# A change to a kernel

A Trainium2 kernel in Tile. Each change is traced through the code before it is run; then its result is given, and at the end why.

## The inputs

From the reference program:

~~~python
kernel_name = 'mk_conv_seq_d2_conv_nchw64_685f7f'
~~~

The reference program's inputs, by name, type and shape:

~~~text
x: float32 [32, 64, 56, 56]
L0_conv_W2: float32 [8, 8, 36]
L0_conv_b2: float32 [64]
L0_conv_W3: float32 [8, 8, 120]
L0_conv_b3: float32 [64]
L0_conv_beta2: float32 [1, 64, 1, 1]
L0_conv_beta3: float32 [1, 64, 1, 1]
L1_conv_w_inside: float32 [64, 64, 1, 1]
L1_conv_gamma1: float32 [64]
L1_conv_beta1: float32 [64]
L1_conv_mean1: float32 [64]
L1_conv_var1: float32 [64]
L1_conv_w_dw: float32 [64, 1, 3, 3]
L1_conv_gamma2: float32 [64]
L1_conv_beta2: float32 [64]
L1_conv_mean2: float32 [64]
L1_conv_var2: float32 [64]
~~~

## The kernel

This version passes the check below.

~~~python
from contextlib import ExitStack
import numpy as np
import concourse.bass as bass
import concourse.tile as tile
from concourse import mybir
from concourse._compat import with_exitstack
FP = mybir.dt.float32
AF = mybir.ActivationFunctionType
ALU = mybir.AluOpType
AX = mybir.AxisListType
PSUM = bass.MemoryType.PSUM
G = 8
CPG = 8
C = G * CPG
CRED = C // 2
H = W = 56
N = H * W
CR = 7
CH = CR * W
NCH = N // CH
HALF = NCH // 2
QT = 128
NQ = N // QT
TAIL = N - NQ * QT
DW = 2 * W
BANK = 512
NROT = 6
EXT = CPG + NROT - 1
EPS = 1e-5
CONV3_SCALE = 0.1
STEPS = [
    (0, [0, 2, 4, 5]),
    (1, [0, 2, 4, 1]),
    (2, [0, 2, 4, 5]),
    (3, [0, 2, 4, 1]),
    (4, []),
]
NSLOT = 4
NRND = 5
NPROD = sum(1 + len(bs) for _, bs in STEPS)
PERM = np.array([(h * 4 + gl) * CPG + i for h in range(2) for i in range(CPG) for gl in range(4)])
COLS = ["b2", "beta2_0", "b3", "beta3_0", "gamma2", "beta2", "mean2", "var2"]
ROWS = ["beta2_0", "beta3_0", "gamma1", "beta1", "mean1", "var1"]
@with_exitstack
def tile_poly_conv_attention(
    ctx: ExitStack,
    tc: tile.TileContext,
    x: bass.AP,
    wpoly: bass.AP,
    wi: bass.AP,
    wd: bass.AP,
    cols: bass.AP,
    rows: bass.AP,
    out: bass.AP,
):
    nc = tc.nc
    B = out.shape[0]
    NP = B // 2
    IT = 2 * NQ + 1
    before = {}
    def pin(i):
        i = getattr(i, "ins", i)
        if i.engine in before:
            tc.add_manual_dep(
                i,
                before[i.engine],
                mybir.DependencyInfo(mybir.DependencyClass.NoSync, mybir.DependencyReason.DATA),
                reason="order",
            )
        before[i.engine] = i.name
    class Pinned:
        def __init__(self, eng):
            self.eng = eng
        def __getattr__(self, op):
            f = getattr(self.eng, op)
            def call(*args, **kw):
                i = f(*args, **kw)
                pin(i)
                return i
            return call
    pe, dve, act, pool, sync = map(Pinned, (nc.tensor, nc.vector, nc.scalar, nc.gpsimd, nc.sync))
    const = ctx.enter_context(tc.tile_pool(name="const", bufs=1))
    xp = ctx.enter_context(tc.tile_pool(name="xp", bufs=2))
    prp = ctx.enter_context(tc.tile_pool(name="prp", bufs=21))
    yp = ctx.enter_context(tc.tile_pool(name="yp", bufs=1))
    thp = ctx.enter_context(tc.tile_pool(name="thp", bufs=1))
    gp = ctx.enter_context(tc.tile_pool(name="gp", bufs=2))
    ep = ctx.enter_context(tc.tile_pool(name="ep", bufs=4))
    rp = ctx.enter_context(tc.tile_pool(name="rp", bufs=1))
    sp = ctx.enter_context(tc.tile_pool(name="sp", bufs=5))
    ps = ctx.enter_context(tc.tile_pool(name="ps", bufs=1, space=PSUM))
    pa = ctx.enter_context(tc.tile_pool(name="pa", bufs=1, space=PSUM))
    wq = const.tile([128, NRND, 2, 32], FP, name="wq")
    w4 = const.tile([128, 128], FP, name="w4")
    at = 0
    for s, (_, bs) in enumerate(STEPS):
        for h in range(2) if s < NSLOT else ():
            act.dma_start(
                out=wq[s::NSLOT, :, h, :],
                in_=wpoly[h * 32 : h * 32 + 32, at : at + NRND, h * 32 : h * 32 + 32],
            )
        if s == NSLOT:
            act.dma_start(out=w4, in_=wpoly[:, at, :])
        at += 1 + len(bs)
    colt = const.tile([128, len(COLS)], FP, name="colt")
    wdt = const.tile([128, 9], FP, name="wdt")
    wit = const.tile([128, C], FP, name="wit")
    rowt = const.tile([128, len(ROWS), C], FP, name="rowt")
    act.dma_start(out=rowt, in_=rows.partition_broadcast(128))
    for half in (0, C):
        act.dma_start(out=colt[half : half + C, :], in_=cols)
        act.dma_start(out=wdt[half : half + C, :], in_=wd)
        act.dma_start(out=wit[half : half + C, :], in_=wi)
    tpad = const.tile([128, H + 2, W + 2], FP, name="tpad")
    pool.memset(tpad, 0.0)
    NJ = N // DW // 4
    oneh = const.tile([128, NJ, 32], FP, name="oneh")
    pool.memset(oneh, 0.0)
    pool.memset(oneh[:, :, NJ:], 1.0)
    for j in range(NJ):
        pool.memset(oneh[:, j, j : j + 1], 1.0)
    sel = const.tile([128, NJ, C], FP, name="sel")
    ones = const.tile([128, C], FP, name="ones")
    pool.memset(ones, 1.0)
    pool.memset(sel, 0.0)
    for j in range(NJ):
        act.dma_start(out=sel[j::32, j, :], in_=ones[j::32, :])
    def col(name):
        return colt[:, COLS.index(name) : COLS.index(name) + 1]
    def row(name):
        return rowt[:, ROWS.index(name), :]
    def rsqrt_eps(name, var, n):
        v = const.tile([128, n], FP, name=f"v_{name}")
        dve.tensor_scalar(v, var, EPS, None, ALU.add)
        s = const.tile([128, n], FP, name=f"s_{name}")
        act.activation(s, v, AF.Sqrt)
        r = const.tile([128, n], FP, name=f"r_{name}")
        dve.reciprocal(r, s)
        h = const.tile([128, n], FP, name=f"h_{name}")
        dve.tensor_tensor(h, r, r, ALU.mult)
        dve.tensor_tensor(h, h, v, ALU.mult)
        dve.tensor_scalar(h, h, -0.5, 1.5, ALU.mult, ALU.add)
        dve.tensor_tensor(r, r, h, ALU.mult)
        return r
    b3row = const.tile([128, C], FP, name="b3row")
    dve.tensor_scalar(b3row, row("beta3_0"), CONV3_SCALE, None, ALU.mult)
    for k in range(NRND):
        by = row("beta2_0") if k == 0 else b3row
        w = wq[:, k, :, :].rearrange("p h o -> p (h o)")
        dve.tensor_tensor(w, w, by, ALU.mult)
    for half in (0, C):
        w = w4[:, half : half + C]
        dve.tensor_tensor(w, w, row("beta2_0"), ALU.mult)
    bias0 = const.tile([128, 1], FP, name="bias0")
    dve.tensor_tensor(bias0, col("b3"), col("beta3_0"), ALU.mult)
    dve.tensor_scalar(bias0, bias0, CONV3_SCALE, None, ALU.mult)
    t0 = const.tile([128, 1], FP, name="t0")
    dve.tensor_tensor(t0, col("b2"), col("beta2_0"), ALU.mult)
    dve.tensor_tensor(bias0, bias0, t0, ALU.add)
    s1 = rsqrt_eps("bn1", row("var1"), C)
    dve.tensor_tensor(s1, s1, row("gamma1"), ALU.mult)
    dve.tensor_tensor(wit, wit, s1, ALU.mult)
    bias1 = const.tile([128, C], FP, name="bias1")
    dve.tensor_tensor(bias1, row("mean1"), s1, ALU.mult)
    dve.tensor_tensor(bias1, row("beta1"), bias1, ALU.subtract)
    GQ = BANK // C
    bias1r = const.tile([128, GQ, C], FP, name="bias1r")
    for k in range(GQ):
        dve.tensor_copy(bias1r[:, k, :], bias1)
    s2 = rsqrt_eps("bn2", col("var2"), 1)
    dve.tensor_tensor(s2, s2, col("gamma2"), ALU.mult)
    dve.tensor_scalar(wdt, wdt, s2, W / H, ALU.mult, ALU.mult)
    bias2 = const.tile([128, 1], FP, name="bias2")
    dve.tensor_tensor(bias2, col("mean2"), s2, ALU.mult)
    dve.tensor_tensor(bias2, col("beta2"), bias2, ALU.subtract)
    yt = yp.tile([128, 2, N], FP, name="y")
    ys = [yt[:, p, :] for p in range(2)]
    prods = {}
    LOADS = {
        "0": [(0, 1, 0, 0)],
        "a": [(0, 1, 0, 1)],
        "2": [(0, 1, 2, 0)],
        "4": [(0, 1, 4, 0)],
        "b": [(0, 2, 5, 0), (1, 2, 1, 0)],
    }
    def products(n, c, ks, eng):
        prs = {}
        for k in ks:
            b, h = 2 * n + k // 2, k % 2
            xs = {}
            for name, lanes in LOADS.items():
                t = xp.tile([128, CH], FP, name=f"x{name}_{n}_{c}_{k}", tag=f"x{name}")
                for s0, every, d, grow in lanes:
                    src = bass.AP(
                        x.tensor,
                        ((b * 2 + h) * EXT + d) * 4 * N + c * CH,
                        [[N, 32], [grow * 4 * N, NSLOT // every], [1, CH]],
                    )
                    sync.dma_start(out=t[s0::every, :] if every > 1 else t, in_=src)
                xs[name] = t
            quad = prp.tile([128, CH], FP, name=f"p_{n}_{c}_{k}_0", tag="pr")
            eng.tensor_tensor(quad, xs["0"], xs["a"], ALU.mult)
            mine = [quad]
            for r, of in enumerate(("0", "2", "4", "b")):
                p = prp.tile([128, CH], FP, name=f"p_{n}_{c}_{k}_{r + 1}", tag="pr")
                eng.tensor_tensor(p, quad, xs[of], ALU.mult)
                mine.append(p)
            prs[k] = mine
        xc = xp.tile([128, CH], FP, name=f"xc_{n}_{c}_{ks[0]}", tag="xc")
        x4 = xp.tile([128, CH], FP, name=f"x4_{n}_{c}_{ks[0]}", tag="x4")
        for t, d in ((xc, 0), (x4, 4)):
            for k in ks:
                src = bass.AP(
                    x.tensor, ((4 * n + k) * EXT + d) * 4 * N + c * CH, [[N, 32], [1, CH]]
                )
                sync.dma_start(out=t[k * 32 : k * 32 + 32, :], in_=src)
        at = slice(ks[0] * 32, ks[-1] * 32 + 32)
        p4 = prp.tile([128, CH], FP, name=f"p4_{n}_{c}_{ks[0]}", tag="pr")
        eng.tensor_tensor(p4[at], xc[at], x4[at], ALU.mult)
        prods[n, c, ks] = prs, p4, xc
    def poly(n, c, ks):
        prs, p4, xc = prods.pop((n, c, ks))
        at = slice(ks[0] * 32, ks[-1] * 32 + 32)
        p = ps.tile([128, HALF, BANK], FP, name=f"py_{n}_{c}_{ks[0]}", tag="ps")
        for r in range(NRND + 1):
            for k in ks:
                pe.matmul(
                    out=p[k * 32 : k * 32 + 32, 0, :CH],
                    lhsT=wq[:, r, k % 2, :] if r < NRND else w4[at, k * 32 : k * 32 + 32],
                    rhs=prs[k][r] if r < NRND else p4[at],
                    start=(r == 0),
                    stop=(r == NRND),
                )
        dve.scalar_tensor_tensor(
            ys[n % 2][at, bass.ts(c, CH)], p[at, 0, :CH], bias0[at], xc[at], ALU.add, ALU.add
        )
    ths = {}
    gts = {}
    def load_theta(b):
        y = ys[b // 2 % 2]
        p0 = (b % 2) * C
        th = thp.tile([128, N], FP, name=f"th_{b}", tag=f"th{b % 2}")
        for r in range(4):
            sync.dma_start(out=th[r * 32 : r * 32 + 32, :], in_=y[p0 : p0 + CRED, :])
        ths[b] = th
    def g_step(n, k, images):
        y = ys[n % 2]
        shared = k == NQ // GQ
        p = ps.tile([128, HALF, BANK], FP, name=f"pg_{n}_{k}_{images[0]}", tag="ps")
        for j in images:
            if (n, j) not in gts:
                gts[n, j] = gp.tile([128, NQ, C], FP, name=f"g{j}_{n}", tag=f"g{j}", bufs=1 + j)
            if shared and (n, 2) not in gts:
                gts[n, 2] = gp.tile([128, C], FP, name=f"gx_{n}", tag="gx")
        for q in range(1 if shared else GQ):
            for j in images:
                k0 = (k * GQ + q) * QT
                o0, m = (j * C, TAIL) if shared else (0, QT)
                pe.matmul(
                    out=p[o0 : o0 + m, j, q * C : (q + 1) * C],
                    lhsT=y[j * C : j * C + C, k0 : k0 + m],
                    rhs=wit[j * C : j * C + C, :],
                    start=True,
                    stop=True,
                )
        dsts = []
        for j in images:
            if shared:
                at = slice(j * C, j * C + C)
                src, dst, by = p[at, j, :C], gts[n, 2][at, :], bias1[at, :]
            else:
                dst = gts[n, j][:, k * GQ : (k + 1) * GQ, :].rearrange("p q c -> p (q c)")
                src, by = p[:, j, :], bias1r.rearrange("p q c -> p (q c)")
            dve.tensor_tensor(dst, src, by, ALU.add)
            dsts.append(dst)
        for dst in dsts:
            dve.tensor_scalar(dst, dst, 0.0, 6.0, ALU.max, ALU.min)
    def tile_at(t):
        n, r = divmod(t, IT)
        return n, (0 if r < NQ else 2 if r == NQ else 1), r % (NQ + 1)
    es = {}
    stats = {}
    avs = {}
    def scores(t, half):
        n, kind, q = tile_at(t)
        if half == 0:
            es[t] = ep.tile([128, N], FP, name=f"e_{t}", tag="e")
            mx = sp.tile([128, 2], FP, name=f"mx_{t}", tag="mx")
            nm = sp.tile([128, 1], FP, name=f"nm_{t}", tag="nm")
            z = sp.tile([128, 1], FP, name=f"z_{t}", tag="z")
            rz = sp.tile([128, 1], FP, name=f"rz_{t}", tag="rz")
            stats[t] = mx, nm, z, rz
        p = ps.tile([128, HALF, BANK], FP, name=f"ps_{t}_{half}", tag="ps")
        for j in range(HALF):
            r = j * 32
            c = half * HALF + j
            for i in (0, 1) if kind == 2 else (kind,):
                th = ths[2 * n + i][r : r + CRED, :]
                o0, k0, m = (i * C, NQ * QT, TAIL) if kind == 2 else (0, q * QT, QT)
                pe.matmul(
                    out=p[o0 : o0 + m, j, :CH],
                    lhsT=th[:, k0 : k0 + m],
                    rhs=th[:, bass.ts(c, CH)],
                    start=True,
                    stop=True,
                )
        e = es[t][:, half * HALF * CH : (half + 1) * HALF * CH]
        dve.tensor_scalar(
            e.rearrange("p (j c) -> p j c", c=CH), p[:, :, :CH], 1.0, None, ALU.mult, ALU.max,
            accum_out=stats[t][0][:, half : half + 1],
        )
    def first_softmax(t):
        mx, nm, z, _ = stats[t]
        dve.tensor_reduce(nm, mx, AX.X, ALU.max, negate=True)
        act.activation(es[t], es[t], AF.Exp, bias=nm, scale=1.0, accum_out=z)
    def second_softmax(t):
        _, _, z, rz = stats.pop(t)
        dve.reciprocal(rz, z)
        act.activation(es[t], es[t], AF.Exp, scale=rz)
    def attend(t, b, part):
        n, kind, q = tile_at(t)
        e = es[t]
        rows_ = slice((b % 2) * C, (b % 2) * C + C) if kind == 2 else slice(0, 128)
        g = gts[n, kind][rows_, :] if kind == 2 else gts[n, kind][:, q, :]
        first = kind == b % 2 == 0 and q == 0 or kind == 2 and b % 2 == 1
        last = kind == 2 and b % 2 == 0 or kind == b % 2 == 1 and q == NQ - 1
        if first and part == 0:
            avs[b] = pa.tile([128, HALF, BANK], FP, name=f"av_{b}", tag="av")
        av = avs[b]
        for k in (0, 1, 2) if part == 0 else (3,):
            for j in range(4):
                c = 2 * k + j // 2
                pe.matmul(
                    out=av[j * 32 : j * 32 + 32, k, :CH],
                    lhsT=g[:, (j % 2) * 32 : (j % 2) * 32 + 32],
                    rhs=e[rows_, bass.ts(c, CH)],
                    start=first,
                    stop=last,
                    skip_group_check=True,
                )
        if part == 0:
            return
        for j in range(NJ):
            for s in range(4):
                pe.matmul(
                    out=av[s * 32 : s * 32 + 32, HALF - 1, CH : CH + DW],
                    lhsT=oneh[rows_, j, :],
                    rhs=e[rows_, bass.ts(NJ * s + j, DW)],
                    start=False,
                    stop=last and j == NJ - 1,
                    skip_group_check=True,
                )
    nums = {}
    def take(b):
        av = avs.pop(b)
        rd = rp.tile([128, DW], FP, name=f"rd_{b}", tag="rd")
        dve.reciprocal(rd, av[:, HALF - 1, CH : CH + DW])
        num = rp.tile([128, HALF, CH], FP, name=f"num_{b}", tag="num")
        dve.tensor_copy(num, av[:, :, :CH])
        nums[b] = rd, num
    def normalise(b):
        rd, num = nums.pop(b)
        o0 = (b % 2) * C
        pd = ps.tile([128, HALF, BANK], FP, name=f"pd_{b}", tag="ps")
        for j in range(NJ):
            r = 2 * j
            pieces = [(r, 2)] if r + 1 != CR else [(r, 1), (r + 1, 1)]
            for r, nr in pieces:
                hf, at, fr = r // CR, r % CR * W, (r - 2 * j) * W
                for k in range(HALF):
                    pe.matmul(
                        out=pd[hf * C : hf * C + C, k, at : at + nr * W],
                        lhsT=sel[k * 32 : k * 32 + 32, j, :],
                        rhs=rd[k * 32 : k * 32 + 32, fr : fr + nr * W],
                        start=True,
                        stop=True,
                    )
        for hf in range(2):
            at = slice(hf * C, hf * C + C)
            dst = tpad[o0 : o0 + C, 1 : 1 + H, 1 : 1 + W].rearrange(
                "p (k u r) w -> p u k r w", u=2, r=CR
            )[:, hf]
            dve.tensor_tensor(
                dst,
                num[at].rearrange("p k (r w) -> p k r w", w=W),
                pd[at, :, :CH].rearrange("p k (r w) -> p k r w", w=W),
                ALU.mult,
            )
    NB = 4
    BR = H // NB
    def conv_step(n, k):
        b, k = divmod(k, 9)
        y = ys[n % 2][:, bass.ts(b, BR * W)]
        yr = y.rearrange("p (r w) -> p r w", w=W)
        dy, dx = divmod(k, 3)
        if k == 0:
            dve.tensor_scalar(y, y, bias2, None, ALU.add)
        dve.scalar_tensor_tensor(
            yr,
            tpad[:, b * BR + dy : b * BR + dy + BR, dx : dx + W],
            wdt[:, k : k + 1],
            yr,
            ALU.mult,
            ALU.add,
        )
        if k == 8:
            sync.dma_start(
                out=out[2 * n : 2 * n + 2].rearrange("b c n -> (b c) n")[:, bass.ts(b, BR * W)],
                in_=y,
            )
    beside = {}
    def put(t, place, what):
        beside.setdefault((t, place), []).append(what)
    def run(t, place):
        for f in beside.pop((t, place), []):
            f()
    LAG = 3
    ALL = (0, 1, 2, 3)
    NG = NQ // GQ + 1
    last = NP * IT
    def put_poly(n, ks, steps, eng):
        for c, t in enumerate(steps):
            put(steps[c - 1] if c else t - 4, "loads", lambda c=c: products(n, c, ks, eng))
            put(t, "end", lambda c=c: poly(n, c, ks))
    for c in range(NCH):
        put(-1, "end", lambda c=c: products(0, c, (0, 1), dve))
        put(-1, "end", lambda c=c: poly(0, c, (0, 1)))
    put(-1, "end", lambda: load_theta(0))
    put(-1, "end", lambda: g_step(0, 0, (0,)))
    for k in range(1, NG):
        put(k, "end", lambda k=k: g_step(0, k, (0,)))
    for c in range(NCH):
        put(0 if c < 2 else 2 * c, "loads", lambda c=c: products(0, c, (2, 3), pool))
        put(2 * c + 3, "end", lambda c=c: poly(0, c, (2, 3)))
    put(18, "end", lambda: load_theta(1))
    for k in range(NG):
        put(18 + k, "end", lambda k=k: g_step(0, k, (1,)))
    for n in range(NP):
        base = n * IT
        if n:
            put(base + 2, "loads", lambda n=n: load_theta(2 * n + 1))
        for k in range(36):
            put(base + IT + LAG + 2 + k // 2, "gap", lambda n=n, k=k: conv_step(n, k))
        if n + 1 < NP:
            first, apart = (20, 3.7) if n == 0 else (10, 4.7)
            steps = [base + int(first + apart * c) for c in range(NCH)]
            put_poly(n + 1, ALL, steps, pool)
            put(steps[-1], "end", lambda n=n: load_theta(2 * n + 2))
            for k in range(NG):
                put(steps[-1] + 1 + k, "end", lambda n=n, k=k: g_step(n + 1, k, (0, 1)))
    run(-1, "end")
    pending = []
    t = 0
    while t < last + LAG or beside or pending:
        u = t - LAG
        new, old = t < last, 0 <= u < last
        todo = []
        if old:
            n, kind, q = tile_at(u)
            todo = [2 * n, 2 * n + 1] if kind == 2 else [2 * n + kind]
        run(t, "loads")
        if new:
            scores(t, 0)
        run(t, "gap")
        if old:
            attend(u, todo[0], 0)
        if new:
            scores(t, 1)
            first_softmax(t)
        if 0 <= t - 1 < last:
            second_softmax(t - 1)
        if old:
            attend(u, todo[0], 1)
        if pending:
            normalise(pending.pop())
        if old and (kind == 2 or kind == 1 and q == NQ - 1):
            take(todo[0])
            pending.append(todo[0])
        if len(todo) == 2:
            attend(u, todo[1], 0)
            attend(u, todo[1], 1)
        if old:
            del es[u]
        run(t, "end")
        t += 1
def _poly_weights(w2, w3):
    i2, j2 = np.triu_indices(CPG)
    at2 = {ij: k for k, ij in enumerate(zip(i2.tolist(), j2.tolist()))}
    t3 = [(i, j, k) for i in range(CPG) for j in range(i, CPG) for k in range(j, CPG)]
    at3 = {ijk: k for k, ijk in enumerate(t3)}
    wts = np.zeros((2, 2, CPG, 4, NPROD, 2, 2, CPG, 4), np.float32)
    seen = set()
    p = 0
    def place(w, at, p, offsets):
        for i in range(CPG):
            m = tuple(sorted((i + o) % CPG for o in offsets))
            if m in seen:
                continue
            seen.add(m)
            for img in range(2):
                for g in range(G):
                    h, gl = divmod(g, 4)
                    wts[img, h, i, gl, p, img, h, :, gl] = w[g, :, at[m]]
    for a, bs in STEPS:
        place(w2, at2, p, (0, a))
        for k, b in enumerate(bs):
            place(w3, at3, p + 1 + k, (0, a, b))
        p += 1 + len(bs)
    assert len(seen) == len(at2) + len(at3)
    return wts.reshape(128, NPROD, 128)
def kernel(**inputs):
    import concourse.bacc as _bacc
    from concourse.bass_utils import run_bass_kernel_spmd as _run
    a = {k: np.asarray(v) for k, v in inputs.items()}
    B = a["x"].shape[0]
    xg = a["x"].reshape(B, 2, 4, CPG, N).transpose(0, 1, 3, 2, 4)
    xg = np.concatenate([xg, xg[:, :, : EXT - CPG]], axis=2).reshape(B, 2, EXT * 4, N)
    vec = {
        "b2": a["L0_conv_b2"],
        "b3": a["L0_conv_b3"],
        "beta2_0": a["L0_conv_beta2"].reshape(C),
        "beta3_0": a["L0_conv_beta3"].reshape(C),
        **{k: a[f"L1_conv_{k}"] for k in ("gamma1", "beta1", "mean1", "var1")},
        **{k: a[f"L1_conv_{k}"] for k in ("gamma2", "beta2", "mean2", "var2")},
    }
    vec = {k: v[PERM] for k, v in vec.items()}
    arrays = {
        "x": xg,
        "wpoly": _poly_weights(a["L0_conv_W2"], a["L0_conv_W3"]),
        "wi": a["L1_conv_w_inside"].reshape(C, C)[PERM][:, PERM].T,
        "wd": a["L1_conv_w_dw"].reshape(C, 9)[PERM],
        "cols": np.stack([vec[k] for k in COLS], axis=1),
        "rows": np.stack([vec[k] for k in ROWS], axis=0),
    }
    arrays = {f"in_{k}_dram": np.ascontiguousarray(v) for k, v in arrays.items()}
    nc = _bacc.Bacc("TRN2", target_bir_lowering=False, num_devices=1)
    args = [
        nc.dram_tensor(k, v.shape, mybir.dt.from_np(v.dtype), kind="ExternalInput").ap()
        for k, v in arrays.items()
    ]
    args.append(nc.dram_tensor("out_0_dram", (B, C, N), FP, kind="ExternalOutput").ap())
    with tile.TileContext(nc) as tc:
        tile_poly_conv_attention(tc, *args)
    r = _run(nc, [arrays], core_ids=[0])
    got = r.results[0]["out_0_dram"]
    res = np.empty_like(got)
    res[:, PERM] = got
    return res.reshape(B, C, H, W)
~~~

## The check

Each version is built for the chip and then run in the instruction-level simulator with its race detector on. The run must end, and the outputs must be finite and agree with the reference within bounds. A version can fail by a data race, a semaphore race, a deadlock, NaN or inf, wrong values, a read of memory that it has not written, or a refusal by the build. The simulator fills memory that was never written with NaN and refuses most reads of bytes that still belong to an earlier tile. Tile gives a tile its slot at its first write; tiles of one tag take their slots in the order in which the code first writes them, while other ready work may be reordered; a deadlock over slots is found when the kernel is built.

## Change 1, to the kernel above

~~~diff
--- before.py
+++ after.py
@@ -15,15 +15,19 @@
 CRED = C // 2
 H = W = 56
 N = H * W
-CR = 7
-CH = CR * W
+CH = 7 * W
 NCH = N // CH
 HALF = NCH // 2
 QT = 128
 NQ = N // QT
 TAIL = N - NQ * QT
-DW = 2 * W
 BANK = 512
+NK = 3
+LEFT = N // 2 - NK * BANK
+DW = 128
+AUX = LEFT + DW
+PCH = BANK - AUX
+PCS = [(p, min(PCH, N - p)) for p in range(0, N, PCH)]
 NROT = 6
 EXT = CPG + NROT - 1
 EPS = 1e-5
@@ -81,15 +85,17 @@
     pe, dve, act, pool, sync = map(Pinned, (nc.tensor, nc.vector, nc.scalar, nc.gpsimd, nc.sync))
     const = ctx.enter_context(tc.tile_pool(name="const", bufs=1))
     xp = ctx.enter_context(tc.tile_pool(name="xp", bufs=2))
-    prp = ctx.enter_context(tc.tile_pool(name="prp", bufs=21))
+    prp = ctx.enter_context(tc.tile_pool(name="prp", bufs=8))
     yp = ctx.enter_context(tc.tile_pool(name="yp", bufs=1))
     thp = ctx.enter_context(tc.tile_pool(name="thp", bufs=1))
     gp = ctx.enter_context(tc.tile_pool(name="gp", bufs=2))
     ep = ctx.enter_context(tc.tile_pool(name="ep", bufs=4))
     rp = ctx.enter_context(tc.tile_pool(name="rp", bufs=1))
     sp = ctx.enter_context(tc.tile_pool(name="sp", bufs=5))
+    dram = ctx.enter_context(tc.tile_pool(name="dram", bufs=2, space=bass.MemoryType.DRAM))
     ps = ctx.enter_context(tc.tile_pool(name="ps", bufs=1, space=PSUM))
     pa = ctx.enter_context(tc.tile_pool(name="pa", bufs=1, space=PSUM))
+    px = ctx.enter_context(tc.tile_pool(name="px", bufs=1, space=PSUM))
     wq = const.tile([128, NRND, 2, 32], FP, name="wq")
     w4 = const.tile([128, 128], FP, name="w4")
     at = 0
@@ -104,27 +110,24 @@
         at += 1 + len(bs)
     colt = const.tile([128, len(COLS)], FP, name="colt")
     wdt = const.tile([128, 9], FP, name="wdt")
-    wit = const.tile([128, C], FP, name="wit")
+    wit = const.tile([128, 2, C], FP, name="wit")
     rowt = const.tile([128, len(ROWS), C], FP, name="rowt")
     act.dma_start(out=rowt, in_=rows.partition_broadcast(128))
-    for half in (0, C):
+    pool.memset(wit, 0.0)
+    for j in range(2):
+        half = j * C
         act.dma_start(out=colt[half : half + C, :], in_=cols)
         act.dma_start(out=wdt[half : half + C, :], in_=wd)
-        act.dma_start(out=wit[half : half + C, :], in_=wi)
-    tpad = const.tile([128, H + 2, W + 2], FP, name="tpad")
-    pool.memset(tpad, 0.0)
-    NJ = N // DW // 4
-    oneh = const.tile([128, NJ, 32], FP, name="oneh")
+        act.dma_start(out=wit[half : half + C, j, :], in_=wi)
+    NS = N // DW // 4
+    oneh = const.tile([128, NS + 1, 32], FP, name="oneh")
     pool.memset(oneh, 0.0)
-    pool.memset(oneh[:, :, NJ:], 1.0)
-    for j in range(NJ):
+    pool.memset(oneh[:, :, NS + 1 :], 1.0)
+    for j in range(NS + 1):
         pool.memset(oneh[:, j, j : j + 1], 1.0)
-    sel = const.tile([128, NJ, C], FP, name="sel")
-    ones = const.tile([128, C], FP, name="ones")
-    pool.memset(ones, 1.0)
-    pool.memset(sel, 0.0)
-    for j in range(NJ):
-        act.dma_start(out=sel[j::32, j, :], in_=ones[j::32, :])
+    ax = px.tile([128, BANK], FP, name="ax")
+    dve.memset(ax, 0.0)
+    tt = const.tile([128, N], FP, name="tt")
     def col(name):
         return colt[:, COLS.index(name) : COLS.index(name) + 1]
     def row(name):
@@ -159,13 +162,13 @@
     dve.tensor_tensor(bias0, bias0, t0, ALU.add)
     s1 = rsqrt_eps("bn1", row("var1"), C)
     dve.tensor_tensor(s1, s1, row("gamma1"), ALU.mult)
-    dve.tensor_tensor(wit, wit, s1, ALU.mult)
+    for j in range(2):
+        dve.tensor_tensor(wit[:, j, :], wit[:, j, :], s1, ALU.mult)
     bias1 = const.tile([128, C], FP, name="bias1")
     dve.tensor_tensor(bias1, row("mean1"), s1, ALU.mult)
     dve.tensor_tensor(bias1, row("beta1"), bias1, ALU.subtract)
-    GQ = BANK // C
-    bias1r = const.tile([128, GQ, C], FP, name="bias1r")
-    for k in range(GQ):
+    bias1r = const.tile([128, PCH // C, C], FP, name="bias1r")
+    for k in range(PCH // C):
         dve.tensor_copy(bias1r[:, k, :], bias1)
     s2 = rsqrt_eps("bn2", col("var2"), 1)
     dve.tensor_tensor(s2, s2, col("gamma2"), ALU.mult)
@@ -183,56 +186,96 @@
         "4": [(0, 1, 4, 0)],
         "b": [(0, 2, 5, 0), (1, 2, 1, 0)],
     }
+    ROOM = {"q": 8, "pr": 13, "xc": 2}
+    taken = dict.fromkeys(ROOM, 0)
     def products(n, c, ks, eng):
-        prs = {}
+        p0, w = PCS[c]
+        ident = f"{n}_{c}_{ks[0]}"
+        def load(name, k):
+            t = xp.tile(
+                [128, PCH], FP, name=f"x{name}_{ident}_{k}",
+                tag="x0" if name == "0" else "xs", bufs=5 if name == "0" else 7,
+            )
+            for s0, every, d, grow in LOADS[name]:
+                src = bass.AP(
+                    x.tensor,
+                    ((4 * n + k) * EXT + d) * 4 * N + p0,
+                    [[N, 32], [grow * 4 * N, NSLOT // every], [1, w]],
+                )
+                sync.dma_start(out=t[s0::every, :w] if every > 1 else t[:, :w], in_=src)
+            return t[:, :w]
+        x0 = {}
+        rounds = [{}]
+        both = []
+        prods[n, c, ks] = rounds, both
+        yield "q", len(ks)
         for k in ks:
-            b, h = 2 * n + k // 2, k % 2
-            xs = {}
-            for name, lanes in LOADS.items():
-                t = xp.tile([128, CH], FP, name=f"x{name}_{n}_{c}_{k}", tag=f"x{name}")
-                for s0, every, d, grow in lanes:
-                    src = bass.AP(
-                        x.tensor,
-                        ((b * 2 + h) * EXT + d) * 4 * N + c * CH,
-                        [[N, 32], [grow * 4 * N, NSLOT // every], [1, CH]],
-                    )
-                    sync.dma_start(out=t[s0::every, :] if every > 1 else t, in_=src)
-                xs[name] = t
-            quad = prp.tile([128, CH], FP, name=f"p_{n}_{c}_{k}_0", tag="pr")
-            eng.tensor_tensor(quad, xs["0"], xs["a"], ALU.mult)
-            mine = [quad]
-            for r, of in enumerate(("0", "2", "4", "b")):
-                p = prp.tile([128, CH], FP, name=f"p_{n}_{c}_{k}_{r + 1}", tag="pr")
-                eng.tensor_tensor(p, quad, xs[of], ALU.mult)
-                mine.append(p)
-            prs[k] = mine
-        xc = xp.tile([128, CH], FP, name=f"xc_{n}_{c}_{ks[0]}", tag="xc")
-        x4 = xp.tile([128, CH], FP, name=f"x4_{n}_{c}_{ks[0]}", tag="x4")
-        for t, d in ((xc, 0), (x4, 4)):
+            x0[k] = load("0", k)
+            xa = load("a", k)
+            q = prp.tile([128, PCH], FP, name=f"q_{ident}_{k}", tag="q", bufs=ROOM["q"])[:, :w]
+            eng.tensor_tensor(q, x0[k], xa, ALU.mult)
+            rounds[0][k] = q
+        for r, of in enumerate(("0", "2", "4", "b")):
+            rounds.append({})
+            yield "pr", len(ks)
             for k in ks:
-                src = bass.AP(
-                    x.tensor, ((4 * n + k) * EXT + d) * 4 * N + c * CH, [[N, 32], [1, CH]]
-                )
-                sync.dma_start(out=t[k * 32 : k * 32 + 32, :], in_=src)
+                xr = x0[k] if of == "0" else load(of, k)
+                p = prp.tile([128, PCH], FP, name=f"p_{ident}_{k}_{r}", tag="pr", bufs=ROOM["pr"])[:, :w]
+                eng.tensor_tensor(p, rounds[0][k], xr, ALU.mult)
+                rounds[-1][k] = p
         at = slice(ks[0] * 32, ks[-1] * 32 + 32)
-        p4 = prp.tile([128, CH], FP, name=f"p4_{n}_{c}_{ks[0]}", tag="pr")
-        eng.tensor_tensor(p4[at], xc[at], x4[at], ALU.mult)
-        prods[n, c, ks] = prs, p4, xc
-    def poly(n, c, ks):
-        prs, p4, xc = prods.pop((n, c, ks))
+        yield "xc", 1
+        yield "pr", 1
+        for d in (0, 4):
+            t = xp.tile([128, PCH], FP, name=f"xc{d}_{ident}", tag=f"xc{d}", bufs=ROOM["xc"])
+            for k in ks:
+                src = bass.AP(x.tensor, ((4 * n + k) * EXT + d) * 4 * N + p0, [[N, 32], [1, w]])
+                sync.dma_start(out=t[k * 32 : k * 32 + 32, :w], in_=src)
+            both.append(t[at, :w])
+        p4 = prp.tile([128, PCH], FP, name=f"p4_{ident}", tag="pr", bufs=ROOM["pr"])[at, :w]
+        eng.tensor_tensor(p4, both[0], both[1], ALU.mult)
+        rounds.append({k: p4 for k in ks})
+    feeds = []
+    def advance():
+        while feeds:
+            gen, need = feeds[0]
+            if need is None:
+                need = next(gen, False)
+                if need is False:
+                    feeds.pop(0)
+                    continue
+            feeds[0] = gen, need
+            tag, m = need
+            if taken[tag] + m > ROOM[tag]:
+                return
+            taken[tag] += m
+            feeds[0] = gen, None
+    def feed(n, c, ks, eng):
+        feeds.append((products(n, c, ks, eng), None))
+    def clear():
+        dve.memset(ax[:, AUX:], 0.0)
+    def poly(n, c, ks, rs):
+        p0, w = PCS[c]
+        rounds = prods[n, c, ks][0]
         at = slice(ks[0] * 32, ks[-1] * 32 + 32)
-        p = ps.tile([128, HALF, BANK], FP, name=f"py_{n}_{c}_{ks[0]}", tag="ps")
-        for r in range(NRND + 1):
+        for r in rs:
             for k in ks:
                 pe.matmul(
-                    out=p[k * 32 : k * 32 + 32, 0, :CH],
+                    out=ax[k * 32 : k * 32 + 32, AUX : AUX + w],
                     lhsT=wq[:, r, k % 2, :] if r < NRND else w4[at, k * 32 : k * 32 + 32],
-                    rhs=prs[k][r] if r < NRND else p4[at],
-                    start=(r == 0),
+                    rhs=rounds[r][k],
+                    start=False,
                     stop=(r == NRND),
+                    skip_group_check=True,
                 )
+            taken["pr" if r else "q"] -= 1 if r == NRND else len(ks)
+    def poly_out(n, c, ks):
+        p0, w = PCS[c]
+        at = slice(ks[0] * 32, ks[-1] * 32 + 32)
+        xc = prods.pop((n, c, ks))[1][0]
+        taken["xc"] -= 1
         dve.scalar_tensor_tensor(
-            ys[n % 2][at, bass.ts(c, CH)], p[at, 0, :CH], bias0[at], xc[at], ALU.add, ALU.add
+            ys[n % 2][at, p0 : p0 + w], ax[at, AUX : AUX + w], bias0[at], xc, ALU.add, ALU.add
         )
     ths = {}
     gts = {}
@@ -243,37 +286,54 @@
         for r in range(4):
             sync.dma_start(out=th[r * 32 : r * 32 + 32, :], in_=y[p0 : p0 + CRED, :])
         ths[b] = th
-    def g_step(n, k, images):
+    def g_in(n, qs, images):
         y = ys[n % 2]
-        shared = k == NQ // GQ
-        p = ps.tile([128, HALF, BANK], FP, name=f"pg_{n}_{k}_{images[0]}", tag="ps")
-        for j in images:
-            if (n, j) not in gts:
-                gts[n, j] = gp.tile([128, NQ, C], FP, name=f"g{j}_{n}", tag=f"g{j}", bufs=1 + j)
-            if shared and (n, 2) not in gts:
-                gts[n, 2] = gp.tile([128, C], FP, name=f"gx_{n}", tag="gx")
-        for q in range(1 if shared else GQ):
-            for j in images:
-                k0 = (k * GQ + q) * QT
-                o0, m = (j * C, TAIL) if shared else (0, QT)
+        if n not in gts:
+            gts[n] = (
+                gp.tile([128, NQ, 2, C], FP, name=f"g_{n}", tag="g"),
+                gp.tile([128, C], FP, name=f"gx_{n}", tag="gx"),
+            )
+        w = len(images) * C
+        kr = slice(0, 128) if len(images) == 2 else slice(images[0] * C, images[0] * C + C)
+        for i, q in enumerate(qs):
+            to = AUX + i * w
+            if q < NQ:
                 pe.matmul(
-                    out=p[o0 : o0 + m, j, q * C : (q + 1) * C],
-                    lhsT=y[j * C : j * C + C, k0 : k0 + m],
-                    rhs=wit[j * C : j * C + C, :],
-                    start=True,
+                    out=ax[:, to : to + w],
+                    lhsT=y[kr, bass.ts(q, QT)],
+                    rhs=wit[kr, images[0] : images[-1] + 1, :].rearrange("p j c -> p (j c)"),
+                    start=False,
                     stop=True,
+                    skip_group_check=True,
                 )
-        dsts = []
-        for j in images:
-            if shared:
-                at = slice(j * C, j * C + C)
-                src, dst, by = p[at, j, :C], gts[n, 2][at, :], bias1[at, :]
             else:
-                dst = gts[n, j][:, k * GQ : (k + 1) * GQ, :].rearrange("p q c -> p (q c)")
-                src, by = p[:, j, :], bias1r.rearrange("p q c -> p (q c)")
+                for j in images:
+                    pe.matmul(
+                        out=ax[j * C : j * C + C, to : to + C],
+                        lhsT=y[kr, q * QT :],
+                        rhs=wit[kr, j, :],
+                        start=False,
+                        stop=True,
+                        skip_group_check=True,
+                    )
+    def g_out(n, qs, images):
+        gq, gx = gts[n]
+        whole = [q for q in qs if q < NQ]
+        w = len(images) * C
+        todo = []
+        if whole:
+            m = len(whole)
+            dst = gq[:, whole[0] : whole[0] + m, images[0] : images[-1] + 1, :]
+            src = ax[:, AUX : AUX + m * w].rearrange("p (q j c) -> p q j c", q=m, c=C)
+            by = bias1r[:, : m * len(images), :].rearrange("p (q j) c -> p q j c", q=m)
+            todo.append((dst, src, by))
+        if len(whole) < len(qs):
+            at = slice(images[0] * C, images[-1] * C + C)
+            to = AUX + len(whole) * w
+            todo.append((gx[at, :], ax[at, to : to + C], bias1[at, :]))
+        for dst, src, by in todo:
             dve.tensor_tensor(dst, src, by, ALU.add)
-            dsts.append(dst)
-        for dst in dsts:
+        for dst, _, _ in todo:
             dve.tensor_scalar(dst, dst, 0.0, 6.0, ALU.max, ALU.min)
     def tile_at(t):
         n, r = divmod(t, IT)
@@ -321,137 +381,214 @@
         n, kind, q = tile_at(t)
         e = es[t]
         rows_ = slice((b % 2) * C, (b % 2) * C + C) if kind == 2 else slice(0, 128)
-        g = gts[n, kind][rows_, :] if kind == 2 else gts[n, kind][:, q, :]
+        g = gts[n][1][rows_, :] if kind == 2 else gts[n][0][:, q, kind, :]
         first = kind == b % 2 == 0 and q == 0 or kind == 2 and b % 2 == 1
         last = kind == 2 and b % 2 == 0 or kind == b % 2 == 1 and q == NQ - 1
-        if first and part == 0:
-            avs[b] = pa.tile([128, HALF, BANK], FP, name=f"av_{b}", tag="av")
-        av = avs[b]
-        for k in (0, 1, 2) if part == 0 else (3,):
-            for j in range(4):
-                c = 2 * k + j // 2
+        if part == 0:
+            if first:
+                avs[b] = pa.tile([128, NK, BANK], FP, name=f"av_{b}", tag="av")
+            for k in range(NK):
+                for j in range(4):
+                    pe.matmul(
+                        out=avs[b][j * 32 : j * 32 + 32, k, :],
+                        lhsT=g[:, (j % 2) * 32 : (j % 2) * 32 + 32],
+                        rhs=e[rows_, bass.ts(2 * k + j // 2, BANK)],
+                        start=first,
+                        stop=last,
+                        skip_group_check=True,
+                    )
+            return
+        for j in range(4):
+            pe.matmul(
+                out=ax[j * 32 : j * 32 + 32, :LEFT],
+                lhsT=g[:, (j % 2) * 32 : (j % 2) * 32 + 32],
+                rhs=e[rows_, 2 * NK * BANK + j // 2 * LEFT : 2 * NK * BANK + (j // 2 + 1) * LEFT],
+                start=False,
+                stop=last,
+                skip_group_check=True,
+            )
+        for j in range(NS + 1):
+            for s in range(4):
+                w = DW if j < NS else TAIL
+                p0 = (4 * j + s) * DW if j < NS else N - TAIL
                 pe.matmul(
-                    out=av[j * 32 : j * 32 + 32, k, :CH],
-                    lhsT=g[:, (j % 2) * 32 : (j % 2) * 32 + 32],
-                    rhs=e[rows_, bass.ts(c, CH)],
-                    start=first,
+                    out=ax[s * 32 : s * 32 + 32, LEFT : LEFT + w],
+                    lhsT=oneh[rows_, j, :],
+                    rhs=e[rows_, p0 : p0 + w],
+                    start=False,
                     stop=last,
                     skip_group_check=True,
                 )
+    nums = {}
+    def take(b, part):
         if part == 0:
+            nums[b] = [
+                rp.tile([128, NK, BANK], FP, name=f"num_{b}", tag="num"),
+                rp.tile([128, AUX], FP, name=f"nd_{b}", tag="nd"),
+            ]
+        num, nd = nums[b]
+        for k in (0, 1) if part == 0 else (2,):
+            dve.tensor_copy(num[:, k, :], avs[b][:, k, :])
+        if part == 1:
+            dve.tensor_copy(nd, ax[:, :AUX])
+            dve.memset(ax[:, :AUX], 0.0)
+            del avs[b]
+    def invert(b):
+        nd = nums[b][1]
+        dve.reciprocal(nd[:, LEFT:], nd[:, LEFT:])
+    def spread(b, part):
+        nd = nums[b][1]
+        if part == 0:
+            scr = dram.tile([1, N], FP, name=f"scr_{b}", tag="scr")
+            nums[b].append(scr)
+            for s in range(4):
+                sync.dma_start(
+                    out=scr[0, : NS * 4 * DW].rearrange("(j s c) -> j s c", s=4, c=DW)[:, s, :],
+                    in_=nd[s * 32 : s * 32 + NS, LEFT:],
+                )
+            sync.dma_start(out=scr[:, N - TAIL :], in_=nd[NS : NS + 1, LEFT : LEFT + TAIL])
             return
-        for j in range(NJ):
-            for s in range(4):
-                pe.matmul(
-                    out=av[s * 32 : s * 32 + 32, HALF - 1, CH : CH + DW],
-                    lhsT=oneh[rows_, j, :],
-                    rhs=e[rows_, bass.ts(NJ * s + j, DW)],
-                    start=False,
-                    stop=last and j == NJ - 1,
-                    skip_group_check=True,
-                )
-    nums = {}
-    def take(b):
-        av = avs.pop(b)
-        rd = rp.tile([128, DW], FP, name=f"rd_{b}", tag="rd")
-        dve.reciprocal(rd, av[:, HALF - 1, CH : CH + DW])
-        num = rp.tile([128, HALF, CH], FP, name=f"num_{b}", tag="num")
-        dve.tensor_copy(num, av[:, :, :CH])
-        nums[b] = rd, num
-    def normalise(b):
-        rd, num = nums.pop(b)
-        o0 = (b % 2) * C
-        pd = ps.tile([128, HALF, BANK], FP, name=f"pd_{b}", tag="ps")
-        for j in range(NJ):
-            r = 2 * j
-            pieces = [(r, 2)] if r + 1 != CR else [(r, 1), (r + 1, 1)]
-            for r, nr in pieces:
-                hf, at, fr = r // CR, r % CR * W, (r - 2 * j) * W
-                for k in range(HALF):
-                    pe.matmul(
-                        out=pd[hf * C : hf * C + C, k, at : at + nr * W],
-                        lhsT=sel[k * 32 : k * 32 + 32, j, :],
-                        rhs=rd[k * 32 : k * 32 + 32, fr : fr + nr * W],
-                        start=True,
-                        stop=True,
-                    )
+        scr = nums[b][2]
+        rb = rp.tile([128, N // 2], FP, name=f"rb_{b}", tag="rb")
+        nums[b].append(rb)
         for hf in range(2):
             at = slice(hf * C, hf * C + C)
-            dst = tpad[o0 : o0 + C, 1 : 1 + H, 1 : 1 + W].rearrange(
-                "p (k u r) w -> p u k r w", u=2, r=CR
-            )[:, hf]
-            dve.tensor_tensor(
-                dst,
-                num[at].rearrange("p k (r w) -> p k r w", w=W),
-                pd[at, :, :CH].rearrange("p k (r w) -> p k r w", w=W),
-                ALU.mult,
-            )
-    NB = 4
+            src = scr[0, : 2 * NK * BANK].rearrange("(k u c) -> k u c", u=2, c=BANK)[:, hf, :]
+            sync.dma_start(
+                out=rb[at, : NK * BANK].rearrange("p (k c) -> p k c", c=BANK),
+                in_=src.partition_broadcast(C),
+            )
+            src = scr[0, 2 * NK * BANK + hf * LEFT : 2 * NK * BANK + (hf + 1) * LEFT]
+            sync.dma_start(out=rb[at, NK * BANK :], in_=src.partition_broadcast(C))
+    def normalise(b, k):
+        num, nd, _, rb = nums[b]
+        if k < NK:
+            dve.tensor_tensor(num[:, k, :], num[:, k, :], rb[:, bass.ts(k, BANK)], ALU.mult)
+        else:
+            dve.tensor_tensor(nd[:, :LEFT], nd[:, :LEFT], rb[:, NK * BANK :], ALU.mult)
+    def place(b):
+        num, nd, _, _ = nums.pop(b)
+        o0 = (b % 2) * C
+        for hf in range(2):
+            at = slice(hf * C, hf * C + C)
+            dst = tt[o0 : o0 + C, : 2 * NK * BANK].rearrange("p (k u c) -> p k u c", u=2, c=BANK)
+            sync.dma_start(out=dst[:, :, hf, :], in_=num[at])
+            to = 2 * NK * BANK + hf * LEFT
+            sync.dma_start(out=tt[o0 : o0 + C, to : to + LEFT], in_=nd[at, :LEFT])
+    NB = 8
     BR = H // NB
-    def conv_step(n, k):
-        b, k = divmod(k, 9)
-        y = ys[n % 2][:, bass.ts(b, BR * W)]
-        yr = y.rearrange("p (r w) -> p r w", w=W)
-        dy, dx = divmod(k, 3)
-        if k == 0:
-            dve.tensor_scalar(y, y, bias2, None, ALU.add)
+    TAPS = [(4, 1, 1)] + [(k, *divmod(k, 3)) for k in range(9) if k != 4]
+    def conv_step(n, i):
+        b, i = divmod(i, 9)
+        k, dy, dx = TAPS[i]
+        y = ys[n % 2]
+        blk = y[:, bass.ts(b, BR * W)]
+        if i == 0:
+            dve.tensor_scalar(blk, blk, bias2, None, ALU.add)
+        r0, r1 = max(b * BR, 1 - dy), min(b * BR + BR, H + 1 - dy)
+        x0, x1 = max(0, 1 - dx), min(W, W + 1 - dx)
+        yr = y.rearrange("p (r w) -> p r w", w=W)[:, r0:r1, x0:x1]
+        tr = tt.rearrange("p (r w) -> p r w", w=W)
         dve.scalar_tensor_tensor(
             yr,
-            tpad[:, b * BR + dy : b * BR + dy + BR, dx : dx + W],
+            tr[:, r0 + dy - 1 : r1 + dy - 1, x0 + dx - 1 : x1 + dx - 1],
             wdt[:, k : k + 1],
             yr,
             ALU.mult,
             ALU.add,
         )
-        if k == 8:
+        if i == 8:
             sync.dma_start(
                 out=out[2 * n : 2 * n + 2].rearrange("b c n -> (b c) n")[:, bass.ts(b, BR * W)],
-                in_=y,
+                in_=blk,
             )
     beside = {}
-    def put(t, place, what):
-        beside.setdefault((t, place), []).append(what)
-    def run(t, place):
-        for f in beside.pop((t, place), []):
+    def put(t, at, what):
+        beside.setdefault((t, at), []).append(what)
+    def run(t, at):
+        for f in beside.pop((t, at), []):
             f()
     LAG = 3
-    ALL = (0, 1, 2, 3)
-    NG = NQ // GQ + 1
+    ALL, ONE, TWO = (0, 1, 2, 3), (0, 1), (2, 3)
+    NPC = len(PCS)
     last = NP * IT
-    def put_poly(n, ks, steps, eng):
-        for c, t in enumerate(steps):
-            put(steps[c - 1] if c else t - 4, "loads", lambda c=c: products(n, c, ks, eng))
-            put(t, "end", lambda c=c: poly(n, c, ks))
-    for c in range(NCH):
-        put(-1, "end", lambda c=c: products(0, c, (0, 1), dve))
-        put(-1, "end", lambda c=c: poly(0, c, (0, 1)))
-    put(-1, "end", lambda: load_theta(0))
-    put(-1, "end", lambda: g_step(0, 0, (0,)))
-    for k in range(1, NG):
-        put(k, "end", lambda k=k: g_step(0, k, (0,)))
-    for c in range(NCH):
-        put(0 if c < 2 else 2 * c, "loads", lambda c=c: products(0, c, (2, 3), pool))
-        put(2 * c + 3, "end", lambda c=c: poly(0, c, (2, 3)))
-    put(18, "end", lambda: load_theta(1))
-    for k in range(NG):
-        put(18 + k, "end", lambda k=k: g_step(0, k, (1,)))
+    uncleared = []
+    def wipe():
+        if uncleared:
+            uncleared.clear()
+            clear()
+    def unit(t, todo, out_):
+        def go():
+            wipe()
+            todo()
+            if out_ is not None:
+                out_()
+                uncleared.append(1)
+        put(t, "aux", go)
+    def poly_unit(n, c, ks, steps):
+        per = (NRND + 1) // len(steps)
+        for i, t in enumerate(steps):
+            rs = range(i * per, i * per + per)
+            unit(
+                t,
+                lambda rs=rs: poly(n, c, ks, rs),
+                (lambda: poly_out(n, c, ks)) if i == len(steps) - 1 else None,
+            )
+    def g_unit(n, qs, images, t):
+        unit(t, lambda: g_in(n, qs, images), lambda: g_out(n, qs, images))
+    G2 = [list(range(q, q + 2)) for q in range(0, NQ, 2)]
+    G2[-1].append(NQ)
+    G5 = [list(range(q, min(q + 5, NQ + 1))) for q in range(0, NQ + 1, 5)]
+    def ready(qs):
+        end = min(N, (qs[-1] + 1) * QT)
+        return next(c for c, (p, w) in enumerate(PCS) if p + w >= end)
+    for c in range(NPC):
+        put(-1, "aux", lambda c=c: (feed(0, c, ONE, dve), advance()))
+        poly_unit(0, c, ONE, [-1])
+        if c == NPC - 1:
+            put(-1, "aux", lambda: load_theta(0))
+        for qs in G5:
+            if ready(qs) == c:
+                g_unit(0, qs, (0,), -1)
+    for c in range(NPC):
+        put(0, "feed", lambda c=c: feed(0, c, TWO, pool))
+        poly_unit(0, c, TWO, [2 * c + 1, 2 * c + 2])
+    put(2 * NPC + 1, "loads", lambda: load_theta(1))
+    for i, qs in enumerate(G5):
+        g_unit(0, qs, (1,), 2 * NPC + 1 + i // 2)
     for n in range(NP):
         base = n * IT
         if n:
             put(base + 2, "loads", lambda n=n: load_theta(2 * n + 1))
-        for k in range(36):
-            put(base + IT + LAG + 2 + k // 2, "gap", lambda n=n, k=k: conv_step(n, k))
         if n + 1 < NP:
-            first, apart = (20, 3.7) if n == 0 else (10, 4.7)
-            steps = [base + int(first + apart * c) for c in range(NCH)]
-            put_poly(n + 1, ALL, steps, pool)
-            put(steps[-1], "end", lambda n=n: load_theta(2 * n + 2))
-            for k in range(NG):
-                put(steps[-1] + 1 + k, "end", lambda n=n, k=k: g_step(n + 1, k, (0, 1)))
-    run(-1, "end")
-    pending = []
+            per = 2 if n == 0 else 3
+            t = base + (2 * NPC + 4 if n == 0 else 8)
+            for c in range(NPC):
+                put(base + (6 if n == 0 else 3), "feed", lambda n=n, c=c: feed(n + 1, c, ALL, pool))
+                poly_unit(n + 1, c, ALL, list(range(t, t + per)))
+                t += per
+                if c == NPC - 1:
+                    put(t, "loads", lambda n=n: load_theta(2 * n + 2))
+                for qs in G2:
+                    if ready(qs) == c:
+                        g_unit(n + 1, qs, (0, 1), t)
+                        t += n > 0
+            assert t <= base + IT
+        for b, end in ((2 * n, base + NQ), (2 * n + 1, base + IT - 1)):
+            t = end + LAG
+            put(t + 1, "gap2", lambda b=b: invert(b))
+            put(t + 2, "loads", lambda b=b: spread(b, 0))
+            put(t + 3, "loads", lambda b=b: spread(b, 1))
+            t = t + 4 if b % 2 else base + 31
+            for k in range(NK + 1):
+                put(t, "gap" if k < 2 else "gap2", lambda b=b, k=k: normalise(b, k))
+            put(t + 1, "loads", lambda b=b: place(b))
+        t = base + IT + LAG + 4
+        for i in range(9 * NB):
+            put(t + i // 3, "gap2" if i % 3 == 2 else "gap", lambda n=n, i=i: conv_step(n, i))
+    run(-1, "aux")
     t = 0
-    while t < last + LAG or beside or pending:
+    while t < last + LAG or beside:
         u = t - LAG
         new, old = t < last, 0 <= u < last
         todo = []
@@ -459,8 +596,11 @@
             n, kind, q = tile_at(u)
             todo = [2 * n, 2 * n + 1] if kind == 2 else [2 * n + kind]
         run(t, "loads")
+        run(t, "feed")
+        advance()
         if new:
             scores(t, 0)
+        wipe()
         run(t, "gap")
         if old:
             attend(u, todo[0], 0)
@@ -469,19 +609,21 @@
             first_softmax(t)
         if 0 <= t - 1 < last:
             second_softmax(t - 1)
+        run(t, "gap2")
         if old:
             attend(u, todo[0], 1)
-        if pending:
-            normalise(pending.pop())
+        run(t, "aux")
         if old and (kind == 2 or kind == 1 and q == NQ - 1):
-            take(todo[0])
-            pending.append(todo[0])
+            take(todo[0], 0)
+            if kind == 2:
+                take(todo[0], 1)
+            else:
+                beside.setdefault((t + 1, "gap"), []).insert(0, lambda b=todo[0]: take(b, 1))
         if len(todo) == 2:
             attend(u, todo[1], 0)
             attend(u, todo[1], 1)
         if old:
             del es[u]
-        run(t, "end")
         t += 1
 def _poly_weights(w2, w3):
     i2, j2 = np.triu_indices(CPG)
~~~

### Trace

1. Hunks, in order.
 - Constants: NK=3, LEFT=1568-1536=32, DW=128, AUX=160, PCH=352, and PCS with nine pieces (the last is 320 wide).
 - Pools: `dram` added, and `px` with one PSUM bank. The PSUM tile `av` shrinks to three banks.
 - Constants in SBUF: `wit` becomes block diagonal, `oneh` has 7 columns of selectors, `tt` is new, and `tpad` and `sel` go; `ax` is new in PSUM.
 - `products` becomes a generator with slot counts in `taken`.
 - `poly`, `g_in` and the last part of `attend` accumulate in `ax` with `start=False`.
 - `take`, `invert`, `spread`, `normalise` and `place` pass reciprocals through DRAM.
 - `conv_step` clips its ranges instead of padding. The schedule is rewritten.

2. PSUM space: `ps` holds 4 banks, `pa` 3 and `px` 1, so 8 of 8.

3. SBUF bytes per partition.
 - const: 1280+512+32+64+512+1536+896+12544+256+32+32+1024+128+256+1280+32 = 20416.
 - xp: (5+7+2+2)*1408 = 22528. prp: 21*1408 = 29568.
 - yp, thp and gp: 25088 each. ep: 50176. rp: 6144+640+6272 = 13056. sp: 640.
 - The total is 211648 against about 208 KiB. It fits with about 1,200 to spare.

4. Does `start=False` everywhere on `ax` add stale data? `dve.memset(ax, 0.0)` precedes all of it. The Trainium skill (PSUM) says zero is the one seed that is safe whether a written bit is set or clear, provided no matmul there has `first_mm`. None in this bank has it. Each reuse is preceded by `clear()` through `wipe()`, or by `dve.memset(ax[:, :AUX], 0.0)` in `take`.

5. Can two units share columns AUX: while one is half summed?
 - TWO: steps 2c+1 and 2c+2, ending at 18. The g units follow at 19, 20 and 21.
 - n=0, next pair: pieces start at 22, two steps each, ending at 39. A g unit sits at the next piece's first t, but it was put earlier in that list.
 - n≥1: three steps per piece, each g unit with its own step: 8+27+12=47, within `assert t <= base + IT`.
 No overlap exists.

6. Does `poly` index a round that is not emitted yet?
 - TWO, t=0: piece 0 takes pr 9 and piece 1 reaches 13. t=1 frees 4, then t=2 emits piece 1's rounds 3 and 4. t=2 frees 5, and t=3 emits its p4. Step 4 needs it, so it is there.
 - ALL: q=4 and rounds 1..3 take 12, and round 4 waits. The first step frees 8, the next advance emits round 4 and p4, and the second step uses them.
 - Three-step form: rounds 0,1 free 4, then round 4 brings 12 and p4 13; rounds 2,3 and 4,5 follow.
 Every `pr` slot wait therefore points to a matmul already emitted. No slot cycle appears.

7. `g_in` with both images: w=128, and two q use 256 columns. The tail lands at 160+256..480, inside 512. Image 0 columns get y0 times wi plus zeros times y1, and both halves of y are written by ALL. A single image uses 5*64=320 columns. `bias1r` has 5 rows, enough for m*len(images) of 5 or 4.

8. `take` at an even image: both parts precede `attend(u, todo[1], 0)`. At an odd image, part 1 is inserted first in "gap" of t+1, before the next `attend`. That order covers both the new `av` write and `ax[:, :AUX]`. `invert` in "gap2" comes after it.

9. Layout of the reciprocals: row j of block s sums positions (4j+s)*128. `spread` writes `[:, s, :]` of (j s c), and row 6, columns 32..95, gives the last 64. `rb` reads chunk 2k+hf, matching partitions hf*64 of `num`. The leftovers at 3072+hf*32 match as well.

10. Does the reciprocal meet a zero? Rows 7..31 sum everything, because of `oneh[:, :, NS + 1 :]`. Row 6 of each block gets only TAIL=64 columns: `oneh[:, j, 6]` is 0 for j<6, and the j=6 matmul writes `LEFT : LEFT + w` with w=64. Columns 96..159 of row 6 are exactly 0, so `dve.reciprocal(nd[:, LEFT:], nd[:, LEFT:])` makes inf there. Readers: `nd[s * 32 : s * 32 + NS, LEFT:]` takes rows 0..5, the tail takes `LEFT : LEFT + TAIL`, and `normalise` and `place` take `:LEFT`. No reader touches the inf. It harms only if the run rejects an infinite intermediate, and the printed lines do not settle that.

11. Timeline of `tt`, relative to base: the previous pair's conv runs at 7..30. `place(2n)` is at 32, `place(2n+1)` at 56 in "loads", and conv starts at 56 in "gap". The slots num, nd and rb are filled at 27 and 51 and finished at 32 and 56. No overwrite comes early.

12. y reuse: conv of pair n-1 finishes block b at 9+3b. Pieces of pair n+1 are written at 10, 14, 18, 23 and later, needing blocks 0, 1, 2, 3 (done at 9, 12, 15, 18). The first margin is one step and still correct. `load_theta` of each image follows its last poly piece.

13. `conv_step` borders: dy=0 starts at row 1 and reads row 0. dy=2 stops at row 54 and reads row 55. Columns behave alike. The centre tap and the bias come first, and the output DMA follows i==8.

14. Ordering and operands: every new access goes through pool tiles, so Tile places the waits, the DRAM write to read included. It also serializes PE and DVE in `ax`'s bank. GpSimd touches only SBUF, and no DMA touches PSUM. In kind 2 the row-0 and row-64 matmuls into `ax` are separated by `take`'s copy and memset.

15. Weighing: indices, slots, space and schedules close. The riskiest new access is the in-place reciprocal over row 6, whose infinities are kept out of the result by `nd[NS : NS + 1, LEFT : LEFT + TAIL]`. If infinite intermediates are refused, it would fail there with certainty. The forecast leans to a pass, with that as the main alternative.

Verdict before the run: it passes the check (chance of passing: 60 in 100).

### Result

The version passed the check. It also gave the right result on a Trainium2 chip.

## Why change 1 passed

A near version deadlocked:

~~~text
DeadlockException: Deadlock detected!
Tile ps_32_0_4515 (needed by I-4516, InstMatmult from kernel.py::81) is waiting for a slot of tag 'ps' of pool 'ps' (bufs=1); all of that tag's slots are held by ps_31_1_4353.
Tile p_1_6_0_1_3_3952 (needed by I-3953, InstTensorTensor from kernel.py::81) is waiting for a slot of tag 'pr' of pool 'prp' (bufs=13); all of that tag's slots are held by p_1_6_0_0_0_3904, p_1_6_0_0_1_3914, p_1_6_0_0_2_3930, p_1_6_0_0_3_3947, p_1_6_0_1_0_3906, p_1_6_0_1_1_3918, p_1_6_0_1_2_3934, p_1_6_0_2_0_3908, p_1_6_0_2_1_3922, p_1_6_0_2_2_3938, p_1_6_0_3_0_3910, p_1_6_0_3_1_3926, p_1_6_0_3_2_3942.
[cut]
~~~

From that version to this one (the hunks that bear on the fault; 2 others are left out):

~~~diff
--- before.py
+++ after.py
@@ -187,4 +187,6 @@
         "b": [(0, 2, 5, 0), (1, 2, 1, 0)],
     }
+    ROOM = {"q": 8, "pr": 13, "xc": 2}
+    taken = dict.fromkeys(ROOM, 0)
     def products(n, c, ks, eng):
         p0, w = PCS[c]
@@ -205,29 +207,50 @@
         x0 = {}
         rounds = [{}]
+        both = []
+        prods[n, c, ks] = rounds, both
+        yield "q", len(ks)
         for k in ks:
             x0[k] = load("0", k)
             xa = load("a", k)
-            q = prp.tile([128, PCH], FP, name=f"q_{ident}_{k}", tag="q")[:, :w]
+            q = prp.tile([128, PCH], FP, name=f"q_{ident}_{k}", tag="q", bufs=ROOM["q"])[:, :w]
             eng.tensor_tensor(q, x0[k], xa, ALU.mult)
             rounds[0][k] = q
         for r, of in enumerate(("0", "2", "4", "b")):
             rounds.append({})
+            yield "pr", len(ks)
             for k in ks:
                 xr = x0[k] if of == "0" else load(of, k)
-                p = prp.tile([128, PCH], FP, name=f"p_{ident}_{k}_{r}", tag="pr", bufs=13)[:, :w]
+                p = prp.tile([128, PCH], FP, name=f"p_{ident}_{k}_{r}", tag="pr", bufs=ROOM["pr"])[:, :w]
                 eng.tensor_tensor(p, rounds[0][k], xr, ALU.mult)
                 rounds[-1][k] = p
         at = slice(ks[0] * 32, ks[-1] * 32 + 32)
-        both = []
+        yield "xc", 1
+        yield "pr", 1
         for d in (0, 4):
-            t = xp.tile([128, PCH], FP, name=f"xc{d}_{ident}", tag=f"xc{d}")
+            t = xp.tile([128, PCH], FP, name=f"xc{d}_{ident}", tag=f"xc{d}", bufs=ROOM["xc"])
             for k in ks:
                 src = bass.AP(x.tensor, ((4 * n + k) * EXT + d) * 4 * N + p0, [[N, 32], [1, w]])
                 sync.dma_start(out=t[k * 32 : k * 32 + 32, :w], in_=src)
             both.append(t[at, :w])
-        p4 = prp.tile([128, PCH], FP, name=f"p4_{ident}", tag="pr", bufs=13)[at, :w]
+        p4 = prp.tile([128, PCH], FP, name=f"p4_{ident}", tag="pr", bufs=ROOM["pr"])[at, :w]
         eng.tensor_tensor(p4, both[0], both[1], ALU.mult)
         rounds.append({k: p4 for k in ks})
-        prods[n, c, ks] = rounds, both[0]
+    feeds = []
+    def advance():
+        while feeds:
+            gen, need = feeds[0]
+            if need is None:
+                need = next(gen, False)
+                if need is False:
+                    feeds.pop(0)
+                    continue
+            feeds[0] = gen, need
+            tag, m = need
+            if taken[tag] + m > ROOM[tag]:
+                return
+            taken[tag] += m
+            feeds[0] = gen, None
+    def feed(n, c, ks, eng):
+        feeds.append((products(n, c, ks, eng), None))
     def clear():
         dve.memset(ax[:, AUX:], 0.0)
@@ -246,8 +269,10 @@
                     skip_group_check=True,
                 )
+            taken["pr" if r else "q"] -= 1 if r == NRND else len(ks)
     def poly_out(n, c, ks):
         p0, w = PCS[c]
         at = slice(ks[0] * 32, ks[-1] * 32 + 32)
-        xc = prods.pop((n, c, ks))[1]
+        xc = prods.pop((n, c, ks))[1][0]
+        taken["xc"] -= 1
         dve.scalar_tensor_tensor(
             ys[n % 2][at, p0 : p0 + w], ax[at, AUX : AUX + w], bias0[at], xc, ALU.add, ALU.add
@@ -538,7 +563,7 @@
         if n + 1 < NP:
             per = 2 if n == 0 else 3
-            t = base + (2 * NPC + 2 if n == 0 else 8)
+            t = base + (2 * NPC + 4 if n == 0 else 8)
             for c in range(NPC):
-                put(t - 4, "loads", lambda n=n, c=c: products(n + 1, c, ALL, pool))
+                put(base + (6 if n == 0 else 3), "feed", lambda n=n, c=c: feed(n + 1, c, ALL, pool))
                 poly_unit(n + 1, c, ALL, list(range(t, t + per)))
                 t += per
@@ -572,4 +597,6 @@
             todo = [2 * n, 2 * n + 1] if kind == 2 else [2 * n + kind]
         run(t, "loads")
+        run(t, "feed")
+        advance()
         if new:
             scores(t, 0)
~~~

The place most easily broken is the 13-slot tag `pr`: one `ALL` piece makes 4*4+1 = 17 such tiles. The near version emitted all of them at once, at `t - 4`. Its message shows the 13 slots held by piece 1_6 and `p_1_6_0_1_3_3952` waiting. Only the matmuls of `poly` free them, and piece 6's stood at steps 32 and 33, on the pinned PE queue behind `scores(32, 0)`, whose `ps_32_0_4515` waits for `ps_31_1_4353`.

The link back is cut. Likely the pinned DVE queue stopped at `normalise` in step 31, ahead of the reader of `ps_31_1`, because the `rb` load from `spread(b, 1)` stood on the sync queue behind piece 7's loads. Those need `xs` slots that blocked Pool products release.

Here `products` yields its need before each round. `if taken[tag] + m > ROOM[tag]:` returns until `poly`, as it is emitted, has lowered the count. So no product is emitted whose `pr` slot depends on a matmul emitted later. The steps still find their rounds in time: rounds 1 to 3 take 12, the first half of `poly` frees 8, and the next `advance()` emits round 4 and p4. The rule comes from the message and the code: in pinned queues, a slot wait ended by work emitted earlier closes no cycle, while one left to work emitted later can.

The trace in hindsight. The forecast was right. Step 6 decided it: it ran the counts by hand and found each `pr` slot freed by a matmul already emitted, though it did not trace the route through sync, DVE and `ps` that an early product would have closed. Step 11 is false in "num, nd and rb are filled at 27 and 51": `rb` is written by `spread(b, 1)` at 30 and 54, and the last part of the odd image's num and nd comes at 52. Its conclusion stands. Step 3's total of 211648 bytes recounts correctly. Step 15 ranked the infinities of row 6 as the main risk; the pass and the correct chip result settle that they do no harm here. No step rested on left-out lines.

To carry over. When products are emitted ahead into a tag with fewer slots than one piece needs, and the queues are pinned, check that every slot wait is ended by a reader emitted earlier, counting the slots step by step.
